# A change to a kernel

A Trainium2 kernel in Tile for eight cores. Each change is traced through the code before it is run; then its result is given, and at the end why.

## The inputs

From the reference program:

~~~python
kernel_name = 'mk_flamingo_gated_d1_seqx_r2_ee2f4d'
~~~

The reference program's inputs, by name, type and shape, before any split over the cores:

~~~text
x: bfloat16 [2, 2048, 512]
ctx_1024: bfloat16 [2, 77, 512]
g_xattn: bfloat16 [1]
g_ffn: bfloat16 [1]
L0_xattn_Wq: bfloat16 [512, 512]
L0_xattn_bq: bfloat16 [512]
L0_xattn_Wk: bfloat16 [512, 512]
L0_xattn_bk: bfloat16 [512]
L0_xattn_Wv: bfloat16 [512, 512]
L0_xattn_bv: bfloat16 [512]
L0_xattn_Wo: bfloat16 [512, 512]
L0_xattn_bo: bfloat16 [512]
L0_ffn_w1: bfloat16 [2048, 512]
L0_ffn_b1: bfloat16 [2048]
L0_ffn_w2: bfloat16 [512, 2048]
L0_ffn_b2: bfloat16 [512]
~~~

## The kernel

This version passes the check below.

~~~python
from contextlib import ExitStack
import concourse.bass as bass
import concourse.tile as tile
from concourse import libnrt, mybir
from concourse.kernels.custom_comms.operand import get_peer_info
F32 = mybir.dt.float32
BF16 = mybir.dt.bfloat16
F16 = mybir.dt.float16
ALU = mybir.AluOpType
ACT = mybir.ActivationFunctionType
AX = mybir.AxisListType
ENG = mybir.EngineType
GROUPS = [list(range(8))]
MESH = ("core_a", "core_b", "hbm")
P = 128
D = 512
NT = 4
S = 77
OFF = 1536.0
ORDER = """
    bn1_0 bn1_1 warm_6 wqk_tr ctr WqTs co_0 WqT_t WkT2 pow_0 ctxT bn1_2
    tg warm_3 kmm nrm_0 bn1_3 warm_1 vtr nrm_1 WoTs co_1 xtr_0 WvT
    kS1 pow_1 kS0 vmm xnT_0 kT_t WoT_t nrm_3 bos nrm_2 vS1 warm_1
    q_00 vS0 xb_1 xb_2 xtr_1 qT_00 q_01 wst1 xnT_1 xb_3 wst2 q_11
    vT_t xb_0 qT_01 wwide s1_00 qT_11 b1t s1_01 mx_00 q_10 mx_02 mx_03
    mx_01 s1_10 qT_10 s1_11 mx_10 mtr_0 s1_20 mx_11 mT_0 mx_13 s2_0 mx_12
    mx_20 ex_02 s1_21 mx_21 ex_00 mx_22 mtr_1 wtr mx_23 mT_1 ex_03 wmx
    mtr_2 s1_30 ex_01 wst_t mT_2 mx_30 s2_1 mx_31 pv_0 wsc ex_13 s1_31
    rc_0 ex_11 wq1a an_00 ex_12 an_01 ex_10 mx_33 atr_0 wq1b mx_32 s2_2
    aT_0 wq2a pv_1 ex_21 wq2b mtr_3 o_0 ex_20 rc_1 an_10 ex_22 an_11
    mT_3 ex_23 wt_a ev_0 pv_2 w1t atr_1 add_0 rc_2 s2_3 an_21 aT_1
    an_20 wt_b w1T_t ex_32 bn2_0 o_1 ex_30 co2_0 ex_31 atr_2 ex_33 pw2_0
    aT_2 nm2_0 pv_3 ev_1 o_2 rc_3 w2t add_1 an_31 an_30 ab_0 ev_2
    atr_3 bn2_1 aT_3 add_2 co2_1 o_3 pw2_1 bn2_2 nm2_1 add_3 co2_2 bn2_3
    pw2_2 co2_3 nm2_2 ab_1 pw2_3 ab_2 nm2_3 ab_3
""".split()
ADD_DVE = (3,)
NORM_DVE = (3,)
def input_shard_spec():
    return {
        "x": ("core_a", ("core_b", "hbm"), None),
        "L0_xattn_Wq": (MESH, None),
        "L0_xattn_Wk": (MESH, None),
        "L0_xattn_Wv": (MESH, None),
        "L0_xattn_Wo": (MESH, None),
        "L0_xattn_bk": (MESH,),
        "L0_xattn_bv": (MESH,),
        "L0_ffn_w1": (MESH, None),
        "L0_ffn_w2": (None, MESH),
    }
def kernel(tc, ins, outs):
    nc = tc.nc
    V, A, G, T = nc.vector, nc.scalar, nc.gpsimd, nc.tensor
    x = ins["x"][:, :, :].flatten_outer_dims()
    ctx = ins["ctx_1024"][:, :, :]
    Wq, Wk, Wv, Wo = (ins["L0_xattn_W" + c][:, :] for c in "qkvo")
    bq, bk, bv, bo = (ins["L0_xattn_b" + c][:] for c in "qkvo")
    w1, w2 = ins["L0_ffn_w1"][:, :], ins["L0_ffn_w2"][:, :]
    b1, b2 = ins["L0_ffn_b1"][:], ins["L0_ffn_b2"][:]
    out = outs[0][:, :, :].flatten_outer_dims()
    es = ExitStack()
    const = es.enter_context(tc.tile_pool(name="const", bufs=1))
    work = es.enter_context(tc.tile_pool(name="work", bufs=2))
    psum = es.enter_context(tc.tile_pool(name="psum", bufs=8, space=bass.MemoryType.PSUM))
    att_cm = tc.tile_pool(name="att", bufs=1)
    att = att_cm.__enter__()
    def ct(shape, dt, name):
        return const.tile(shape, dt, name=name)
    def at(shape, dt, name):
        return att.tile(shape, dt, name=name)
    def one(dt=F32):
        return psum.tile([P, 512 if dt == F32 else 1024], dt, name="one")
    x_sb = ct([P, NT, D], BF16, "x_sb")
    xv = x.rearrange("(p t) d -> p t d", t=NT)
    wqk_n = at([P, D], BF16, "wqk_n")
    wvo_n = at([P, D], BF16, "wvo_n")
    ctx_n = at([S, 2, D], BF16, "ctx_n")
    w1_n = at([P, 2, D], BF16, "w1_n")
    w2_n = at([P, NT, 256], BF16, "w2_n")
    b1row = ct([16, P], BF16, "b1row")
    bk2 = at([1, 2, 64], BF16, "bk2")
    bv_r = at([1, 64], BF16, "bv_r")
    bqz = at([P, D], BF16, "bqz")
    bo_b = at([P, D], BF16, "bo_b")
    bo_s = at([P, D], F32, "bo_s")
    xb = [at([P, D], F32, "xb%d" % t) for t in range(NT)]
    xr = [at([P, D], F32, "xr%d" % t) for t in range(2)]
    dum = ct([P, D], BF16, "dum")
    b2_b = ct([P, D], BF16, "b2_b")
    g_b = ct([P, 2], BF16, "g_b")
    zero1 = ct([P, 1], F32, "zero1")
    scr = ct([P, 1], F32, "scr")
    idf = ct([P, P], F32, "idf")
    idb = ct([P, P], BF16, "idb")
    idh = ct([P, P], F16, "idh")
    nhalf = ct([P, 2], F32, "nhalf")
    ones1 = ct([1, 154], BF16, "ones1")
    onz = at([P, P * 2], BF16, "onz")
    selc = at([P, 32], BF16, "selc")
    sel = at([P, 4, S], BF16, "sel")
    vS = at([S, 8, 2, 33], BF16, "vS")
    ms = [at([P, 4, 32], BF16, "m%d" % t) for t in range(NT)]
    tg = [ct([P, 1], F32, "tg%d" % i) for i in range(2)]
    WqT_s = at([P, 4, 64], BF16, "WqT_s")
    WkT2 = at([P, 4, 2, 64], BF16, "WkT2")
    WvT_s = at([P, 4, 64], BF16, "WvT_s")
    WoT_s = at([P, 4, 64], BF16, "WoT_s")
    ctxT = at([P, 4, 2, S], BF16, "ctxT")
    kS = at([P, 2, 4, S], BF16, "kS")
    xnT = [at([P, 4, 256], BF16, "xnT%d" % h) for h in range(2)]
    qT = [[at([P, 2, 256], BF16, "qT%d%d" % (h, a)) for a in range(2)] for h in range(2)]
    mT = [at([P, P], BF16, "mT%d" % t) for t in range(NT)]
    E = [[at([S, 4, P], BF16, "E%d%d" % (t, j)) for j in range(4)] for t in range(NT)]
    x1 = [ct([P, D], F32, "x1_%d" % t) for t in range(NT)]
    xn2 = [ct([P, D], F16, "xn2_%d" % t) for t in range(NT)]
    xmx = ct([P, NT], F32, "xmx")
    wst = [ct([P, 1], F32, "wst%d" % i) for i in range(2)]
    idq = ct([P, P], F32, "idq")
    wmax = [ct([P, 1], F32, "wmax%d" % i) for i in range(2)]
    winv = [ct([P, 1], F32, "winv%d" % i) for i in range(2)]
    wtmp = [at([P, 1024], F16, "wtmp%d" % i) for i in range(2)]
    w1_q = at([P, 2, D], BF16, "w1_q")
    w2_q = at([P, NT, 256], BF16, "w2_q")
    w1_t = ct([P, 4, 256], BF16, "w1_t")
    w2_t = ct([P, 2, D], BF16, "w2_t")
    b1c = ct([P, 16], F32, "b1c")
    b1s = ct([P, 16], F32, "b1s")
    WqT = ct([P, 4, 8, 64], BF16, "WqT")
    WoT = ct([P, 8, 4, 64], BF16, "WoT")
    kT = ct([P, 8, S], BF16, "kT")
    vT = ct([S, 8, 2, 33], BF16, "vT")
    wst_all = ct([P, 8, 2], F32, "wst_all")
    w1T = ct([P, 8, 4, 256], BF16, "w1T")
    w2T = ct([P, 8, 2, D], BF16, "w2T")
    xst_all = ct([P, 8], F32, "xst_all")
    hst_all = ct([P, 8], F32, "hst_all")
    CHUNKS = [(t, c0, 256) for t in range(NT) for c0 in (0, 256)]
    o_all = [ct([P, 8, w], BF16, "o_all%d" % c) for c, (t, c0, w) in enumerate(CHUNKS)]
    cc = es.enter_context(tc.collective(
        replica_groups=GROUPS,
        shared_outs=[WqT[:], WoT[:], kT[:], vT[:], wst_all[:], w1T[:], w2T[:], xst_all[:], hst_all[:]] + [o[:] for o in o_all],
        sems=17))
    sems = list(cc.sems)
    ms_cm = tc.manual_schedule(engines={ENG.PE, ENG.DVE, ENG.Activation, ENG.Pool})
    ms_cm.__enter__()
    def bcast(dst, src, pat, i, a2a=False):
        kw = dict(rearrange=pat) if a2a else dict(repeat=pat)
        inc = cc.remote_dma_broadcast_einops(dst, src, remote_sem=sems[i], **kw)
        cc.wait_inc(sems[i], inc, acquire=[dst])
    def ld(dst, src):
        nc.sync.dma_start(out=dst, in_=src)
    ld(x_sb[:, 0:2, :], xv[:, 0:2, :])
    ld(wqk_n[0:64, :], Wq)
    ld(wqk_n[64:128, :], Wk)
    ld(ctx_n[:], ctx.rearrange("b s d -> s b d"))
    ld(bk2[:], bk.unsqueeze(0).unsqueeze(1).to_broadcast([1, 2, 64]))
    ld(x_sb[:, 2:4, :], xv[:, 2:4, :])
    ld(g_b[:, 0:1], ins["g_xattn"][:].partition_broadcast(P))
    ld(wvo_n[0:64, :], Wv)
    ld(wvo_n[64:128, :], Wo)
    G.memset(idf[:], 1.0)
    G.affine_select(out=idf[:], in_=idf[:], compare_op=ALU.is_equal, fill=0.0, base=0,
                    pattern=[[-1, P]], channel_multiplier=1)
    V.memset(zero1[:], 0.0)
    G.tensor_scalar(out=idq[:], in0=idf[:], scalar1=1.0 / 127.0, scalar2=1.0, op0=ALU.mult, op1=ALU.mult)
    V.memset(dum[:], 0.0)
    A.activation(out=scr[:], in_=zero1[:], func=ACT.Exp)
    V.memset(bqz[:], 0.0)
    ld(bqz[0:1, :], bq.unsqueeze(0))
    ld(bv_r[:], bv.unsqueeze(0))
    ld(bo_b[:], bo.partition_broadcast(P))
    V.memset(nhalf[:], -0.5)
    V.memset(ones1[:], 1.0)
    V.memset(onz[:], 0.0)
    V.memset(onz[0:1, :], 1.0)
    V.tensor_copy(idb[:], idf[:])
    with nc.allow_low_precision(reason="0/1 values"):
        V.tensor_reduce(out=selc[:], in_=idf[:].rearrange("p (j g) -> p g j", j=4), axis=AX.X, op=ALU.add, negate=True)
    V.tensor_copy(idh[:], idf[:])
    V.tensor_copy(sel[:], selc[:, 0:4].unsqueeze(2).to_broadcast([P, 4, S]))
    for m in ms:
        G.memset(m[:], 0.0)
    G.memset(vS[:], 1.0)
    st = {}
    def warm(n):
        ps = one()
        for _ in range(n):
            T.matmul(ps[:], lhsT=dum[:, 0:P], rhs=dum[:], start=True, stop=True)
    def kslot(g, j):
        return kT[32 * j:32 * j + 32, 2 * g + j // 2, :]
    def qtile(g, j, t):
        return qT[t // 2][g // 2][32 * j:32 * j + 32, g % 2, (t % 2) * P:(t % 2) * P + P]
    def wqk_tr():
        st["qk"] = ps = one(BF16)
        for i in range(4):
            T.transpose(ps[:, i * P:(i + 1) * P], wqk_n[:, i * P:(i + 1) * P], idb[:])
        st["qkv"] = ps[:, 0:512].rearrange("p (i c o) -> p i c o", i=4, c=2)
    def WqTs():
        V.tensor_copy(WqT_s[:], st["qkv"][:, :, 0, :])
    def WqT_t():
        bcast(WqT[:], WqT_s[:], "R p a b -> S p a R b", 0)
    def f_WkT2():
        A.copy(WkT2[:], st["qkv"][:, :, 1:2, :].to_broadcast([P, 4, 2, 64]))
    def bn1(t):
        st["st1", t] = s = ct([P, 6], F32, "ln1_st%d" % t)
        V.bn_stats(out=s[:], in_=x_sb[:, t, :])
    def co(h):
        st["mv1", h] = mv = ct([P, 2, 2], F32, "ln1_mv%d" % h)
        st["rs1", h] = rs = ct([P, 2], F32, "ln1_rs%d" % h)
        for t2 in range(2):
            V.bn_aggr(out=mv[:, t2, :], in_=st["st1", 2 * h + t2][:])
        V.tensor_scalar(out=rs[:], in0=mv[:, :, 1], scalar1=1e-5, scalar2=None, op0=ALU.add)
    def f_pow(h):
        rs = st["rs1", h]
        G.tensor_tensor(out=rs[:], in0=rs[:], in1=nhalf[:], op=ALU.pow)
    def nrm(t):
        mv, rs = st["mv1", t // 2], st["rs1", t // 2]
        st["xn", t] = xn = at([P, D], BF16, "xn1_%d" % t)
        V.tensor_scalar(out=xn[:], in0=x_sb[:, t, :], scalar1=mv[:, t % 2, 0:1], scalar2=rs[:, t % 2:t % 2 + 1],
                        op0=ALU.subtract, op1=ALU.mult)
    def xtr(h):
        st["xt", h] = ps = one(BF16)
        pv = ps[:].rearrange("p (i r) -> p i r", i=4)
        for t2 in range(2):
            for i in range(4):
                T.transpose(pv[:, i, t2 * P:(t2 + 1) * P], st["xn", 2 * h + t2][:, i * P:(i + 1) * P], idb[:])
    def f_xnT(h):
        A.copy(xnT[h][:], st["xt", h][:].rearrange("p (i r) -> p i r", i=4))
    def ctr():
        st["c"] = ps = one(BF16)
        for i in range(4):
            for b in range(2):
                T.transpose(ps[:, i * 256 + b * 128:i * 256 + b * 128 + S], ctx_n[:, b, i * P:(i + 1) * P], idb[0:S, 0:S])
    def f_ctxT():
        A.copy(ctxT[:], st["c"][:].rearrange("p (i b s) -> p i b s", i=4, b=2)[:, :, :, 0:S])
    def kmm():
        st["k"] = ps = one()
        T.matmul(ps[:, 0:154], lhsT=bk2[:], rhs=ones1[:], start=True, stop=False)
        for i in range(4):
            T.matmul(ps[:, 0:154], lhsT=WkT2[:, i, :, :], rhs=ctxT[:, i, :, :], start=False, stop=(i == 3))
    def f_kS(b):
        V.tensor_scalar(out=kS[:, b], in0=st["k"][:, b * S:(b + 1) * S].unsqueeze(1).to_broadcast([P, 4, S]),
                        scalar1=32.0 ** -0.5, scalar2=None, op0=ALU.mult)
        if "kone" in st:
            V.memset(w1_n[:, 0, 0:2], 0.0)
            ld(w1_n[:], w1.rearrange("(t p) i -> p t i", p=P))
            V.memset(w2_n[:, 0, 0:2], 0.0)
            ld(w2_n[:], w2.rearrange("(t p) i -> p t i", p=P))
            ld(g_b[:, 1:2], ins["g_ffn"][:].partition_broadcast(P))
            ld(b1row[:], b1.rearrange("(t p) -> t p", p=P))
            ld(b2_b[:], b2.partition_broadcast(P))
        st["kone"] = 1
    def kT_t():
        bcast(kT[:], kS[:].rearrange("p b c s -> p (b c) s"), "R p S f -> S p R f", 1, a2a=True)
    def f_tg():
        A.activation(out=tg[0][:], in_=g_b[:, 0:1], func=ACT.Tanh)
    def vtr():
        ps = one(BF16)
        for i in range(4):
            T.transpose(ps[:, i * P:(i + 1) * P], wvo_n[:, i * P:(i + 1) * P], idb[:])
        st["vo"] = ps[:, 0:512].rearrange("p (i c o) -> p i c o", i=4, c=2)
    def f_WvT():
        A.copy(WvT_s[:], st["vo"][:, :, 0, :])
    def WoTs():
        A.activation(out=WoT_s[:], in_=st["vo"][:, :, 1, :], func=ACT.Copy, scale=tg[0][:])
    def WoT_t():
        bcast(WoT[:], WoT_s[:], "R p a b -> S p R a b", 3)
    def vmm():
        st["v"] = ps = one()
        for b in range(2):
            o = ps[0:S, b * 64:(b + 1) * 64]
            for i in range(4):
                T.matmul(o, lhsT=ctxT[:, i, b, :], rhs=WvT_s[:, i, :], start=(i == 0), stop=False)
            T.matmul(o, lhsT=ones1[:, 0:S], rhs=bv_r[:], start=False, stop=True)
    def f_vS(b):
        vin = st["v"][0:S, b * 64:(b + 1) * 64].rearrange("p (h d) -> p h d", h=2).unsqueeze(1).to_broadcast([S, 4, 2, 32])
        A.copy(vS[:, 4 * b:4 * b + 4, :, 0:32], vin)
    def vT_t():
        bcast(vT[:].rearrange("p r h d -> p r (h d)"), vS[:].rearrange("p r h d -> p r (h d)"), "R p S f -> S p R f", 2, a2a=True)
    def bos():
        G.tensor_scalar(out=bo_s[:], in0=bo_b[:], scalar1=tg[0][:], scalar2=1.0, op0=ALU.mult, op1=ALU.mult)
    def f_xb(t):
        G.tensor_tensor(out=xb[t][:], in0=x_sb[:, t, :], in1=bo_s[:], op=ALU.add)
    def q(h, a):
        st["q", h, a] = ps = one()
        for g2 in range(2):
            g = 2 * a + g2
            o = ps[:, g2 * 256:g2 * 256 + 256]
            T.matmul(o, lhsT=bqz[:, g * P:(g + 1) * P], rhs=onz[:], start=True, stop=False)
            for i in range(4):
                T.matmul(o, lhsT=WqT[:, i, 2 * g:2 * g + 2, :].rearrange("p r o -> p (r o)"), rhs=xnT[h][:, i, :],
                         start=False, stop=(i == 3))
    def f_qT(h, a):
        A.copy(qT[h][a][:], st["q", h, a][:].rearrange("p (g r) -> p g r", g=2))
    def colmax(dst, wide):
        ps = one()
        T.matmul(ps[:, 0:P], lhsT=wide[:], rhs=idq[:], start=True, stop=True)
        V.tensor_reduce(out=dst, in_=ps[:, 0:P], axis=AX.X, op=ALU.max)
    def f_wst1():
        V.tensor_reduce(out=wst[0][:], in_=w1_n[:], axis=AX.XY, op=ALU.max, apply_absolute_value=True)
    def f_wst2():
        V.tensor_reduce(out=wst[1][:], in_=w2_n[:], axis=AX.XY, op=ALU.max, apply_absolute_value=True)
    def wwide():
        st["ww"] = [at([P, P], F32, "w_wide%d" % i) for i in range(2)]
        for i in range(2):
            V.tensor_scalar(out=st["ww"][i][:], in0=wst[i][:].to_broadcast([P, P]), scalar1=1e-6, scalar2=None, op0=ALU.max)
    def wtr():
        st["wtr"] = ps = one()
        for i in range(2):
            T.matmul(ps[:, i * P:(i + 1) * P], lhsT=st["ww"][i][:], rhs=idq[:], start=True, stop=True)
    def wmx():
        st["wmx"] = m = ct([P, 2], F32, "w_mx")
        V.tensor_reduce(out=m[:], in_=st["wtr"][:, 0:2 * P].rearrange("p (a b) -> p a b", a=2), axis=AX.X, op=ALU.max)
    def wst_t():
        bcast(wst_all[:], st["wmx"][:], "R p f -> S p R f", 4)
    def scale_of(dst, inv, src):
        V.tensor_reduce(out=dst[:], in_=src, axis=AX.X, op=ALU.max)
        V.reciprocal(inv[:], dst[:])
    def wsc():
        for i in range(2):
            V.tensor_reduce(out=wmax[i][:], in_=wst_all[:, :, i], axis=AX.X, op=ALU.max)
        for i in range(2):
            V.reciprocal(winv[i][:], wmax[i][:])
    def wq1(i):
        G.tensor_scalar(out=wtmp[i][:], in0=(w1_n, w2_n)[i][:].rearrange("p a b -> p (a b)"), scalar1=winv[i][:], scalar2=OFF,
                        op0=ALU.mult, op1=ALU.add)
    def wq2(i):
        V.tensor_scalar(out=(w1_q, w2_q)[i][:].rearrange("p a b -> p (a b)"), in0=wtmp[i][:], scalar1=-OFF, scalar2=None, op0=ALU.add)
    def wt_a():
        st["wt"] = ps = one(BF16)
        for i in range(4):
            for j in range(2):
                T.transpose(ps[:, i * 256 + j * P: i * 256 + (j + 1) * P], w1_q[:, j, i * P:(i + 1) * P], idb[:])
    def f_w1t():
        A.copy(w1_t[:], st["wt"][:].rearrange("p (a b) -> p a b", a=4))
    def wt_b():
        st["wtb"] = ps = one(BF16)
        for j in range(2):
            for t in range(4):
                T.transpose(ps[:, j * 512 + t * P: j * 512 + (t + 1) * P], w2_q[:, t, j * P:(j + 1) * P], idb[:])
    def f_w2t():
        A.copy(w2_t[:], st["wtb"][:].rearrange("p (a b) -> p a b", a=2))
    def w1T_t():
        bcast(w1T[:], w1_t[:], "R p a b -> S p R a b", 5)
    def s1(t, p):
        tl = [one(), one()]
        for g in range(4):
            for jj in range(2):
                j = 2 * p + jj
                T.matmul(tl[jj][:, g * S:(g + 1) * S], lhsT=qtile(g, j, t), rhs=kslot(g, j), start=True, stop=True)
        for jj in range(2):
            st["s1", t, 2 * p + jj] = tl[jj]
    def mx(t, j):
        V.tensor_reduce(out=ms[t][:, j, 0:4], in_=st["s1", t, j][:, 0:4 * S].rearrange("p (g s) -> p g s", g=4),
                        axis=AX.X, op=ALU.max)
    def mtr(t):
        st["mtr", t] = ps = one(BF16)
        T.transpose(ps[:, 0:P], ms[t][:].rearrange("p j c -> p (j c)"), idb[:])
    def f_mT(t):
        A.copy(mT[t][:], st["mtr", t][:, 0:P])
    def s2(t):
        tl = [one() for _ in range(4)]
        for g in range(4):
            for j in range(4):
                T.matmul(tl[j][0:S, g * P:(g + 1) * P], lhsT=kslot(g, j), rhs=qtile(g, j, t), start=True, stop=False)
            for j in range(4):
                T.matmul(tl[j][0:S, g * P:(g + 1) * P], lhsT=sel[32 * j:32 * j + 32, g, :], rhs=mT[t][32 * j:32 * j + 32, :],
                         start=False, stop=True)
        st["s2", t] = tl
    def ex(t, j):
        A.activation(out=E[t][j][:].rearrange("p g r -> p (g r)"), in_=st["s2", t][j][0:S, :], func=ACT.Exp)
    def pv(t):
        tl = [one(), one()]
        for h in range(16):
            T.matmul(tl[h // 8][:, (h % 8) * 33:(h % 8) * 33 + 33], lhsT=E[t][h % 4][:, h // 4, :], rhs=vT[:, h // 2, h % 2, :],
                     start=True, stop=True)
        st["pv", t] = [ps[:, 0:264].rearrange("p (h d) -> p h d", h=8) for ps in tl]
    def rc(t):
        st["rc", t] = [work.tile([P, 8, 1], F32, name="rc%d" % a) for a in range(2)]
        for a in range(2):
            V.reciprocal(st["rc", t][a][:], st["pv", t][a][:, :, 32:33])
        st["an", t] = [work.tile([P, 8, 32], BF16, name="an%d" % a) for a in range(2)]
    def an(t, a):
        V.tensor_tensor(out=st["an", t][a][:], in0=st["pv", t][a][:, :, 0:32], in1=st["rc", t][a][:].to_broadcast([P, 8, 32]), op=ALU.mult)
    def atr(t):
        st["atr", t] = ps = one(BF16)
        for g in range(4):
            src = st["an", t][g // 2][:].rearrange("p h d -> p (h d)")
            T.transpose(ps[:, g * P:(g + 1) * P], src[:, (g % 2) * P:(g % 2) * P + P], idb[:])
    def f_aT(t):
        st["aT", t] = a = work.tile([P, 4, P], BF16, name="aT")
        A.copy(a[:], st["atr", t][:, 0:512].rearrange("p (g r) -> p g r", g=4))
    def o(t):
        st["o", t] = ps = one()
        for g in range(4):
            T.matmul(ps[:].rearrange("p (r o) -> p r o", r=8), lhsT=st["aT", t][:, g, :], rhs=WoT[:, :, g, :],
                     start=(g == 0), stop=(g == 3))
    def ev(t):
        A.copy(xr[t % 2][:], st["o", t][:])
    def add(t):
        if t not in ADD_DVE:
            G.tensor_tensor(out=x1[t][:], in0=xr[t % 2][:], in1=xb[t][:], op=ALU.add)
        else:
            V.tensor_tensor(out=x1[t][:], in0=st["o", t][:], in1=xb[t][:], op=ALU.add)
    def bn2(t):
        st["st2", t] = s = work.tile([P, 6], F32, name="ln2_st")
        V.bn_stats(out=s[:], in_=x1[t][:])
    def co2(t):
        mv = work.tile([P, 2], F32, name="ln2_mv")
        st["rs2", t] = rs = work.tile([P, 1], F32, name="ln2_rs")
        st["nm2", t] = nm = work.tile([P, 1], F32, name="ln2_nm")
        V.bn_aggr(out=mv[:], in_=st["st2", t][:])
        V.tensor_scalar(out=rs[:], in0=mv[:, 1:2], scalar1=1e-5, scalar2=None, op0=ALU.add)
        V.tensor_scalar(out=nm[:], in0=mv[:, 0:1], scalar1=-1.0, scalar2=None, op0=ALU.mult)
    def pw2(t):
        rs = st["rs2", t]
        G.tensor_tensor(out=rs[:], in0=rs[:], in1=nhalf[:, 0:1], op=ALU.pow)
    def nm2(t):
        (V if t in NORM_DVE else G).tensor_scalar(out=xn2[t][:], in0=x1[t][:], scalar1=st["nm2", t][:], scalar2=st["rs2", t][:],
                                               op0=ALU.add, op1=ALU.mult)
    xprev = ct([P, 1], F32, "xprev")
    def ab(t):
        if t == NT - 1:
            V.tensor_reduce(out=xprev[:], in_=xmx[:, 0:NT - 1], axis=AX.X, op=ALU.max)
        V.tensor_reduce(out=xmx[:, t:t + 1], in_=xn2[t][:], axis=AX.X, op=ALU.max, apply_absolute_value=True)
    def b1t():
        ps = one(BF16)
        T.transpose(ps[:, 0:16], b1row[:], idb[0:16, 0:16])
        A.copy(b1c[:], ps[:, 0:16])
    fns = dict(warm=warm, b1t=b1t, wqk_tr=wqk_tr, WqTs=WqTs, WqT_t=WqT_t, WkT2=f_WkT2, bn1=bn1, co=co, pow=f_pow, nrm=nrm, xtr=xtr,
               xnT=f_xnT, ctr=ctr, ctxT=f_ctxT, kmm=kmm, kT_t=kT_t, tg=f_tg, vtr=vtr, WvT=f_WvT, WoTs=WoTs, WoT_t=WoT_t,
               vmm=vmm, vT_t=vT_t, bos=bos, xb=f_xb, q=q, qT=f_qT, wst1=f_wst1, wst2=f_wst2, wwide=wwide, wtr=wtr, wmx=wmx,
               wst_t=wst_t, wsc=wsc, wt_a=wt_a, w1t=f_w1t, w1T_t=w1T_t, s1=s1, mx=mx, mtr=mtr, mT=f_mT, s2=s2, ex=ex,
               pv=pv, rc=rc, an=an, atr=atr, aT=f_aT, o=o, ev=ev, add=add, bn2=bn2, co2=co2, pw2=pw2, nm2=nm2, ab=ab)
    fns.update(kS0=lambda: f_kS(0), kS1=lambda: f_kS(1), vS0=lambda: f_vS(0), vS1=lambda: f_vS(1),
               wq1a=lambda: wq1(0), wq2a=lambda: wq2(0), wq1b=lambda: wq1(1), wq2b=lambda: wq2(1), wt_b=wt_b, w2t=f_w2t)
    for name in ORDER:
        if name in fns:
            fns[name]()
        else:
            stem, idx = name.rsplit("_", 1)
            fns[stem](*((int(idx),) if stem == "warm" else (int(c) for c in idx)))
    xTp = [one(F16), one(F16)]
    def xtr2(t):
        for i in range(4):
            T.transpose(xTp[i // 2][:, (i % 2) * 512 + t * P:(i % 2) * 512 + (t + 1) * P], xn2[t][:, i * P:(i + 1) * P], idh[:])
    warm(3)
    xtr2(0)
    xtr2(1)
    warm(2)
    xtr2(2)
    warm(4)
    A.activation(out=tg[1][:], in_=g_b[:, 1:2], func=ACT.Tanh)
    A.activation(out=scr[:], in_=zero1[:], func=ACT.Gelu)
    xwide = ct([P, P], F32, "xwide")
    V.tensor_scalar(out=xwide[:], in0=xmx[:, NT - 1:NT].to_broadcast([P, P]), scalar1=xprev[:], scalar2=1e-6, op0=ALU.max, op1=ALU.max)
    xmxc = ct([P, 1], F32, "xmxc")
    colmax(xmxc[:], xwide)
    bcast(xst_all[:], xmxc[:], "R p f -> S p (R f)", 7)
    bcast(w2T[:], w2_t[:], "R p a b -> S p R a b", 6)
    xtr2(NT - 1)
    warm(4)
    sx = ct([P, 1], F32, "sx")
    xinv = ct([P, 1], F32, "xinv")
    scale_of(sx, xinv, xst_all[:])
    xq = [ct([P, D], BF16, "xq%d" % i) for i in range(4)]
    xtm = [ct([P, D], F16, "xtm%d" % i) for i in range(4)]
    s1c = ct([P, 1], F32, "s1c")
    def xsrc(i):
        return xTp[i // 2][:, (i % 2) * 512:(i % 2) * 512 + 512]
    def xq1(i):
        if i < 2:
            V.tensor_scalar(out=xtm[i][:], in0=xsrc(i), scalar1=xinv[:], scalar2=OFF, op0=ALU.mult, op1=ALU.add)
        else:
            A.activation(out=xtm[i][:], in_=xsrc(i), func=ACT.Copy, scale=xinv[:], bias=OFF)
    def xq2(i):
        V.tensor_scalar(out=xq[i][:], in0=xtm[i][:], scalar1=-OFF, scalar2=None, op0=ALU.add)
    xq1(2)
    xq1(3)
    xq1(0)
    xq2(0)
    xq2(2)
    xq1(1)
    xq2(1)
    xq2(3)
    V.tensor_tensor(out=s1c[:], in0=sx[:], in1=wmax[0][:], op=ALU.mult)
    V.tensor_scalar(out=b1s[:], in0=b1c[:], scalar1=s1c[:], scalar2=None, op0=ALU.mult)
    att_cm.__exit__(None, None, None)
    ffn = es.enter_context(tc.tile_pool(name="ffn", bufs=1, reuse_waits="tile"))
    hT = [ffn.tile([P, 4, D], F32, name="hT%d" % q) for q in range(4)]
    hmx = ct([P, 17], F32, "hmx")
    hprev = ct([P, 1], F32, "hprev")
    KO = (0, 2, 1, 3)
    def f1mm(ps, k, i):
        T.matmul(ps[:], lhsT=w1T[:, k // 2, i, (k % 2) * P:(k % 2 + 1) * P], rhs=xq[i][:], start=(i == 0), stop=(i == 3))
    def f1post(ps, k, c0, w, col):
        h = hT[k // 4][:, k % 4, c0:c0 + w]
        A.activation(out=h, in_=ps[:, c0:c0 + w], func=ACT.Gelu, bias=b1s[:, k:k + 1], scale=s1c[:])
        V.tensor_reduce(out=hmx[:, col:col + 1], in_=h, axis=AX.X, op=ALU.max, apply_absolute_value=True)
    pss = [one() for _ in range(3)]
    for i in KO:
        for k in range(3):
            f1mm(pss[k], k, i)
    for k in range(3):
        f1post(pss[k], k, 0, D, k)
    for k in range(3, 16):
        ps = one()
        for i in KO:
            f1mm(ps, k, i)
        if k < 15:
            f1post(ps, k, 0, D, k)
        else:
            f1post(ps, k, 0, 256, 15)
            V.tensor_reduce(out=hprev[:], in_=hmx[:, 0:16], axis=AX.X, op=ALU.max)
            f1post(ps, k, 256, 256, 16)
    warm(6)
    hwide = ct([P, P], F32, "hwide")
    V.tensor_scalar(out=hwide[:], in0=hmx[:, 16:17].to_broadcast([P, P]), scalar1=hprev[:], scalar2=1e-6, op0=ALU.max, op1=ALU.max)
    hmxc = ct([P, 1], F32, "hmxc")
    colmax(hmxc[:], hwide)
    bcast(hst_all[:], hmxc[:], "R p f -> S p (R f)", 8)
    warm(6)
    sh = ct([P, 1], F32, "sh")
    hinv = ct([P, 1], F32, "hinv")
    scale_of(sh, hinv, hst_all[:])
    hq = [[ffn.tile([P, 4, P], BF16, name="hq%d%d" % (t, q)) for q in range(4)] for t in range(NT)]
    s2c = ct([P, 1], F32, "s2c")
    for t in range(NT):
        htm = [work.tile([P, 4, P], F16, name="htm%d" % q) for q in range(4)]
        def h1(q):
            src = hT[q][:, :, t * P:(t + 1) * P]
            if q % 2:
                A.activation(out=htm[q][:], in_=src, func=ACT.Copy, scale=hinv[:], bias=OFF)
            else:
                V.tensor_scalar(out=htm[q][:], in0=src, scalar1=hinv[:], scalar2=OFF, op0=ALU.mult, op1=ALU.add)
        def h2(q):
            V.tensor_scalar(out=hq[t][q][:], in0=htm[q][:], scalar1=-OFF, scalar2=None, op0=ALU.add)
        h1(1)
        h1(3)
        h1(0)
        h2(0)
        h2(1)
        h1(2)
        h2(2)
        h2(3)
        if t == 0:
            V.tensor_scalar(out=s2c[:], in0=sh[:], scalar1=wmax[1][:], scalar2=tg[1][:], op0=ALU.mult, op1=ALU.mult)
    z = [ffn.tile([P, D], F32, name="z%d" % t) for t in range(NT)]
    b2s = ffn.tile([P, D], F32, name="b2s")
    G.tensor_scalar(out=b2s[:], in0=b2_b[:], scalar1=s2c[:], scalar2=1.0, op0=ALU.mult, op1=ALU.mult)
    for t in range(NT):
        G.tensor_tensor(out=z[t][:], in0=b2s[:], in1=x1[t][:], op=ALU.add)
    def mm2(ps, c, k):
        t, c0, w = CHUNKS[c]
        T.matmul(ps[:, 0:w], lhsT=hq[t][k // 4][:, k % 4, :], rhs=w2T[:, k // 2, k % 2, c0:c0 + w], start=(k == 0), stop=(k == 15))
    def finish(ps, c):
        t, c0, w = CHUNKS[c]
        V.scalar_tensor_tensor(out=o_all[c][:, 0, :], in0=ps[:, 0:w], scalar=s2c[:], in1=z[t][:, c0:c0 + w], op0=ALU.mult, op1=ALU.add)
    pss = [one(), one()]
    for k in range(16):
        for c in range(2):
            mm2(pss[c], c, k)
    for c in range(2):
        finish(pss[c], c)
    for c in range(2, len(CHUNKS)):
        ps = one()
        for k in range(16):
            mm2(ps, c, k)
        finish(ps, c)
    ov = out.rearrange("(r p t) d -> t p r d", t=NT, p=P)
    for arm in tc.SwitchCoreId([ENG.Pool, ENG.SP], n=128):
        node = arm.node_id_4
        rank = arm.logical % 8
        pas = [libnrt.PhysicalAddress.from_phys(libnrt.logical_to_physical_core_id(arm.logical - rank + r, node), node_id=node)
               for r in range(8)]
        if rank:
            peer = get_peer_info(arm.pa, pas[0])
            for c in range(len(CHUNKS)):
                cc.remote_dma(o_all[c][:, rank, :], o_all[c][:, 0, :], remote_sem=sems[9 + c], pid=peer.peer_pid,
                              routing_id=peer.peer_routing_id, dma_engine_mask=peer.peer_dma_mask)
        else:
            total = sum(get_peer_info(pas[r], pas[0]).peer_dma_mask.bit_count() for r in range(1, 8))
            for c, (t, c0, w) in enumerate(CHUNKS):
                cc.wait_inc(sems[9 + c], total, acquire=[o_all[c][:]])
                nc.sync.dma_start(out=ov[t][:, :, c0:c0 + w], in_=o_all[c][:])
    ms_cm.__exit__(None, None, None)
    es.close()
~~~

## The check

Each version is built for the chip and then run in the instruction-level simulator with its race detector on. The run must end, and the outputs must be finite and agree with the reference within bounds. A version can fail by a data race, a semaphore race, a deadlock, NaN or inf, wrong values, a read of memory that it has not written, or a refusal by the build. The simulator fills memory that was never written with NaN and refuses most reads of bytes that still belong to an earlier tile. Tile gives a tile its slot at its first write; tiles of one tag take their slots in the order in which the code first writes them, while other ready work may be reordered; a deadlock over slots is found when the kernel is built.

## Change 1, to the kernel above

~~~diff
--- before.py
+++ after.py
@@ -18,24 +18,24 @@
 S = 77
 OFF = 1536.0
 ORDER = """
-    bn1_0 bn1_1 warm_6 wqk_tr ctr WqTs co_0 WqT_t WkT2 pow_0 ctxT bn1_2
-    tg warm_3 kmm nrm_0 bn1_3 warm_1 vtr nrm_1 WoTs co_1 xtr_0 WvT
-    kS1 pow_1 kS0 vmm xnT_0 kT_t WoT_t nrm_3 bos nrm_2 vS1 warm_1
-    q_00 vS0 xb_1 xb_2 xtr_1 qT_00 q_01 wst1 xnT_1 xb_3 wst2 q_11
-    vT_t xb_0 qT_01 wwide s1_00 qT_11 b1t s1_01 mx_00 q_10 mx_02 mx_03
-    mx_01 s1_10 qT_10 s1_11 mx_10 mtr_0 s1_20 mx_11 mT_0 mx_13 s2_0 mx_12
-    mx_20 ex_02 s1_21 mx_21 ex_00 mx_22 mtr_1 wtr mx_23 mT_1 ex_03 wmx
-    mtr_2 s1_30 ex_01 wst_t mT_2 mx_30 s2_1 mx_31 pv_0 wsc ex_13 s1_31
-    rc_0 ex_11 wq1a an_00 ex_12 an_01 ex_10 mx_33 atr_0 wq1b mx_32 s2_2
-    aT_0 wq2a pv_1 ex_21 wq2b mtr_3 o_0 ex_20 rc_1 an_10 ex_22 an_11
-    mT_3 ex_23 wt_a ev_0 pv_2 w1t atr_1 add_0 rc_2 s2_3 an_21 aT_1
-    an_20 wt_b w1T_t ex_32 bn2_0 o_1 ex_30 co2_0 ex_31 atr_2 ex_33 pw2_0
-    aT_2 nm2_0 pv_3 ev_1 o_2 rc_3 w2t add_1 an_31 an_30 ab_0 ev_2
-    atr_3 bn2_1 aT_3 add_2 co2_1 o_3 pw2_1 bn2_2 nm2_1 add_3 co2_2 bn2_3
-    pw2_2 co2_3 nm2_2 ab_1 pw2_3 ab_2 nm2_3 ab_3
+    bn1_0 bn1_1 warm_6 wqk_tr ctr WqTs co_0 WqT_t WkT2 pow_0 ctxT bn1_3
+    tg warm_3 kmm nrm_0 nrm_1 warm_1 vtr bn1_2 xtr_0 WvT kS0 WoTs
+    kS1 vmm xnT_0 co_1 WoT_t bos vS0 pow_1 q_01 vS1 kT_t xb_3
+    nrm_2 nrm_3 warm_1 q_00 qT_01 vT_t xb_0 wst1 xtr_1 qT_00 xb_1 wst2
+    xnT_1 s1_01 s1_00 xb_2 s1_11 mx_03 q_11 mx_01 mx_02 mx_00 mx_13 s1_10
+    qT_11 b1t mx_12 mtr_0 q_10 mT_0 mx_10 wwide mx_11 s2_0 qT_10 wtr
+    ex_03 mtr_1 s1_31 wmx mT_1 ex_01 mx_32 wst_t s1_30 ex_02 mx_33 ex_00
+    mx_31 s1_20 wsc s2_1 mx_30 wq1b mx_20 ex_13 pv_0 mx_21 ex_11 rc_0
+    wq1a s1_21 ex_12 an_00 an_01 ex_10 mx_23 atr_0 mx_22 mtr_3 pv_1 mT_3
+    wq2a aT_0 mtr_2 s2_3 rc_1 mT_2 an_11 o_0 ex_30 an_10 wq2b ex_31
+    atr_1 ex_32 wt_b aT_1 wt_a ev_0 o_1 ex_33 add_0 w1t s2_2 ev_1
+    bn2_0 w1T_t pv_3 ex_22 add_1 co2_0 ex_20 rc_3 ex_23 an_31 pw2_0 ex_21
+    an_30 bn2_1 nm2_0 w2t atr_3 pv_2 co2_1 aT_3 ab_0 pw2_1 rc_2 o_3
+    nm2_1 an_21 an_20 ab_1 atr_2 aT_2 add_3 o_2 bn2_3 co2_3 add_2 pw2_3
+    bn2_2 co2_2 nm2_3 pw2_2 ab_3 nm2_2 ab_2
 """.split()
-ADD_DVE = (3,)
-NORM_DVE = (3,)
+ADD_DVE = (3, 2)
+NORM_DVE = (3, 2)
 def input_shard_spec():
     return {
         "x": ("core_a", ("core_b", "hbm"), None),
~~~

### Trace

1. The diff, hunk by hunk.
 - `ORDER`: the same stage functions in another sequence, without `ev_2`. It touches the PSUM tag `one` (8 slots), the `work` tags (2 slots each), broadcast sems 0 to 5, and the `xmx` columns.
 - `ADD_DVE = (3, 2)`: `add(2)` moves from Pool to DVE and reads PSUM `st["o", 2]` instead of `xr[0]`.
 - `NORM_DVE = (3, 2)`: `nm2(2)` moves from Pool to DVE.

2. Is every front-end operand written before it is read?
 - `co_0` follows `bn1_0` and `bn1_1`. `co_1` follows `bn1_3` and `bn1_2`. `nrm_0` and `nrm_1` follow `pow_0`; `nrm_2` and `nrm_3` follow `pow_1`.
 - `vmm` follows `ctxT` and `WvT`. `kT_t` follows `kS0` and `kS1`; `vT_t` follows `vS0` and `vS1`; `WoT_t` follows `WoTs`, which follows `tg`.
 - The `kS` halves are swapped. `f_kS` issues the w1, w2, g_ffn, b1 and b2 loads on its second call through `"kone" in st`, now in `kS1`. Readers `wst1`, `wst2` and `b1t` all come later.
 These dependencies hold.

3. Do the broadcasts cross? The new issue order is sem 0, 3, 1, 2, 4, 5, then 7, 6 and 8. Each `bcast` names its own `sems[i]`, and every core runs the same list. No two share a semaphore, so a wait is met only by its own increments. WoT ahead of kT needs only `WoTs` on ScalarE, which depends on `vtr` and `tg`, neither of which needs kT. No cycle there.

4. Attention dependencies.
 - `s1_01` and `s1_00` follow `qT_01` and `qT_00`. `s1_31` comes after `qT_11` and `qT_10`.
 - `mtr_0` follows mx_03, 01, 02, 00. `mtr_1` follows mx_13, 12, 10, 11. `mtr_3` follows mx_32, 33, 31, 30. `mtr_2` follows mx_20, 21, 23, 22.
 - `s2_t` follows `mT_t` for t = 0, 1, 3, 2, and each `pv_t` follows its four `ex`.
 - `wq1b` and `wq1a` follow `wsc`. `wt_b` follows `wq2b`, and `wt_a` follows `wq2a`; the keys `"wtb"` and `"wt"` differ.
 All are in order.

5. Can the PSUM tag run out of eight slots? Live `one` tiles are counted in code order.
 - s1_01 gives 2, s1_00 4, s1_11 6, q_11 7. The five mx up to mx_13 leave 2; s1_10 4; qT_11 3; mx_12 2; mtr_0 and q_10 4; mT_0, mx_10 and mx_11 leave 1.
 - s2_0 5, qT_10 4, wtr 5, ex_03 4, mtr_1 5, s1_31 7; wmx, mT_1, ex_01 and mx_32 leave 3; s1_30 5; ex_02, mx_33, ex_00 and mx_31 leave 1; s1_20 3; s2_1 7.
 - mx_30, mx_20 and ex_13 leave 4; pv_0 6; mx_21 and ex_11 4; s1_21 6; ex_12, an_00, an_01, ex_10 and mx_23 leave 1; atr_0 2; mx_22 1; mtr_3 2; pv_1 4; mT_3 and aT_0 2; mtr_2 3; s2_3 7.
 - mT_2 and an_11 5; o_0 6; ex_30, an_10, ex_31 3; atr_1 4; ex_32 3; wt_b 4; aT_1 3; wt_a 4; ev_0 3; o_1 4; ex_33 and w1t 2; s2_2 6; ev_1 5; pv_3 7.
 - The four ex of t = 2, an_31, an_30 and w2t bring it to 0. The tail atr_3, pv_2, o_3, atr_2, o_2 stays at 3 or under.
 The peak is 7 of 8, so no slot cycle is forced.

6. Do the two-slot `work` tags cycle? `rc` and `an` are made and written in t order 0, 1, 3, 2. The third `an0` waits for `atr_0`, which stands earlier. The third `aT` waits for `o_0` and the fourth for `o_1`, both earlier. `co2_3` reuses the statistics slots of t = 0, released by `nm2_0`; `co2_2` reuses those of t = 1, released by `nm2_1`. Both stand earlier in the list.

7. The engine moves. `add(2)` on VectorE reads one PSUM tensor, `st["o", 2]`, and one SBUF tensor, `xb[2]`. The Trainium skill's PSUM page allows a VectorE instruction one PSUM input. `o_2` precedes `add_2`, and `xb_2` wrote `xb[2]` long before. With `ev_2` gone nothing reads `xr[0]` for t = 2. `nm2(2)` takes `st["nm2", 2]` and `st["rs2", 2]` after `co2_2` and `pw2_2`, all SBUF operands. These are legal and filled.

8. The tail of the list ends `nm2_3 pw2_2 ab_3 nm2_2 ab_2`; before it ended `ab_1 ... ab_2 nm2_3 ab_3`. Does any stage depend on `ab_3` being last? The function reads:
 `if t == NT - 1:` `V.tensor_reduce(out=xprev[:], in_=xmx[:, 0:NT - 1], axis=AX.X, op=ALU.max)`.
 The trips in the new order are:
 - `ab(0)` writes `xmx[:, 0:1]`.
 - `ab(1)` writes `xmx[:, 1:2]`.
 - `ab(3)`: the branch is taken. It reads columns 0, 1 and 2 into `xprev`, then writes column 3.
 - `ab(2)` writes `xmx[:, 2:3]` afterwards.
 So at the reduce, column 2 has no writer yet. Could another line have filled it? `xmx = ct([P, NT], F32, "xmx")` is followed by no memset; its only writer is `xmx[:, t:t + 1]` in `ab`. DVE is under `manual_schedule`, so the later `ab(2)` does not move ahead of the reduce, and dependency tracking makes it at most a write after that read. The read of 128 unwritten fp32 values is certain on every core.

9. What follows from that read. Column 2 is NaN fill, so `xprev` is either a rejected read or a NaN-tainted maximum. It feeds `xwide` as `scalar1=xprev[:]`, then `colmax`, the broadcast on sem 7 and `xinv`. Even if the maximum dropped the NaN, tile 2's magnitude would be missing from the quantisation scale. The later `xwide` uses only `xmx[:, NT - 1:NT]` and `xprev`, so column 2 never reenters.

10. The remaining place is `xtr2`. `xtr2(2)` still comes after `nm2_2` in code and reads `xn2[2]` properly, and the FFN is unchanged.

11. Weighing. PSUM slots, work slots, semaphores and operand legality all close, so nothing earlier at the build is expected. The certain fault is the reduce in `ab(3)` reading `xmx` column 2 before `ab(2)` writes it. The forecast is a failure as a read of never-written memory, with NaN as its visible form the nearest alternative.

Verdict before the run: it reads memory that it has not written, or goes out of bounds (chance of passing: 3 in 100).

### Result

The version read memory that it had not written, or went out of bounds.

~~~text
concourse.bass_interp.WorkerFailure: Worker process crashed during simulation: 1 (exit code 1), 2 (exit code 1), 3 (exit code 1), 4 (exit code 1), 5 (exit code 1), 6 (exit code 1), 7 (exit code 1), 8 (exit code 1)
Worker 1 raised RuntimeError: Attempt to read data for sbuf tensor xmx_184 (id: 84) accessed memory that's partially uninitialized
(The other workers' errors are in this exception's `raised`, and on stderr.)
~~~

## Trying a fix

Step 8 found this fault: the message's tensor `xmx_184` (id 84) is `xmx`, and "partially uninitialized" fits two written columns of the three read. Workers 1 to 8 all crash; the printed error is worker 1's. The repair must give `xprev` three written columns.

~~~diff
--- before.py
+++ after.py
@@ -421,7 +421,8 @@
     xprev = ct([P, 1], F32, "xprev")
     def ab(t):
-        if t == NT - 1:
+        c = (0, 1, 3, 2)[t]
+        if c == NT - 1:
             V.tensor_reduce(out=xprev[:], in_=xmx[:, 0:NT - 1], axis=AX.X, op=ALU.max)
-        V.tensor_reduce(out=xmx[:, t:t + 1], in_=xn2[t][:], axis=AX.X, op=ALU.max, apply_absolute_value=True)
+        V.tensor_reduce(out=xmx[:, c:c + 1], in_=xn2[t][:], axis=AX.X, op=ALU.max, apply_absolute_value=True)
     def b1t():
         ps = one(BF16)
~~~

With `ORDER` kept, `ab_0`, `ab_1` and `ab_3` fill columns 0, 1 and 2. `ab_2` then reduces those three and fills column 3, which `xwide` joins with `xprev`, so all four tiles count once. No tile, slot or semaphore is added. The remaining risk is a later fault that the stopped run hid, such as a race in the new order; a pass is likely. Chance of passing: 92 in 100.

The patched version passed the check.

The pass confirms that no column of `xmx` is read unwritten, and the check found no second fault behind the first. The patched version was not run on a chip. The patch cures the fault and gives up nothing of the change: `ORDER`, `ADD_DVE` and `NORM_DVE` stand. It ties the column table `(0, 1, 3, 2)` to that order. Another place to mend is the list's tail, with `ab_3` after `ab_2`.

## Why change 1 failed

The rule comes from the code of `ab`: the trip that takes the `xprev` branch must come after the trips that write the columns it reads. Before the change the list ran `ab_0`, `ab_1`, `ab_2`, `ab_3`, so the test `t == NT - 1` picked the last trip.

A run on a chip could go wrong too (not run): whatever column 2 held would enter the maximum behind the scale through `xprev` and `xwide`, and tile 2's own maximum would be left out.

The trace in hindsight. The forecast was right. Step 8 decided it: it ran `ab` in the order 0, 1, 3, 2 and found no other writer of column 2. One number in step 5 is wrong. It says "q_11 7", but `mx_03` stands between `s1_11` and `q_11`, so the count there is 6. The later figure of 2 after five `mx` is right, and the peak of 7 still stands at `s1_31`, `s2_1`, `s2_3` and `pv_3`. Step 9 left open whether the read would be refused or would yield NaN; the message settles it as a refusal. The patched version passed with the new order kept, which agrees with the trace's finding that slots, semaphores and operands close.

To carry over. When a stage order is permuted, check each stage whose code tests for a last index (`t == NT - 1`) and reads what the other trips write: that trip must still come after all of them, or the test and the columns must follow the new order.
